# A change to a kernel

A Trainium2 kernel in raw Bass. Each change is traced through the code before it is run; then its result is given, and at the end why.

## The kernel

This version passes the check below. Parts that the changes do not touch are left out, as marked.

~~~python
from contextlib import ExitStack
import concourse.bass as bass
from concourse import mybir
ALU = mybir.AluOpType
ACT = mybir.ActivationFunctionType
F32 = mybir.dt.float32
BF16 = mybir.dt.bfloat16
I32 = mybir.dt.int32
AX_X = mybir.AxisListType.X
# ... lines 10 to 17 stand in the diff
def build_gnn(nc, x, src, dst, edge_type, edge_weight, rel, msg_w, msg_b, upd_w, upd_b, gate_w, gate_b, out):
    N, C = x.shape
    H = C // 2
    E = src.shape[0]
    R = rel.shape[0]
    NB = -(-N // P)
    NBX = NB + 1
    LAST = N - (NB - 1) * P
    ER = max(d for d in range(1, P + 1) if E % d == 0)
    EC = E // ER
    T = -(-((E + NB * (P - 1)) // P) // (DEEP * UNROLL)) * DEEP * UNROLL
    G = T // UNROLL
    PAIRS = G // 2
    ROUNDS = G // DEEP
    RT = max(d for d in range(1, P + 1) if R % d == 0)
    RK = R // RT
    W0 = H + 2
    W1 = C + 2
# ... lines 36 to 43 left out
    CB = C // B4
# ... lines 45 to 51 left out
    assert EC % FB == 0 and C == 2 * P
# ... lines 53 to 59 stand in the diff
            return ctx.enter_context(nc.sbuf_tensor(name, shape, dt))
        def sem(name):
            return ctx.enter_context(nc.semaphore(name))
        bank = [ctx.enter_context(nc.psum_tensor(f"bank{k}", [P, 512], F32)) for k in range(8)]
        nodes = sb("nodes", [P, NBX * C], F32)
        acc0 = sb("acc0", [P, NBX * W0], F32)
# ... lines 66 to 79 stand in the diff
        ident = sb("ident", [P, P], F32)
# ... lines 81 to 135 left out
        gate = sb("gate", [P, RK], F32)
# ... lines 137 to 139 left out
        rg = [ring[:, (2 + q) * UNROLL * W1:(3 + q) * UNROLL * W1] for q in range(2)]
# ... lines 141 to 148 left out
        run_base = ring[:, RING_USED + 2 * C:RING_USED + 2 * C + G]
# ... lines 150 to 156 stand in the diff
        src_block = sb("src_block", [P, UNROLL], I32)
        block_rel = sb("block_rel", [P, UNROLL], F32)
        weight = [sb(f"weight{q}", [P, UNROLL], F32) for q in range(2)]
        block_onehot = [sb(f"block_onehot{q}", [P, UNROLL * NBX], BF16) for q in range(2)]
# ... lines 161 to 171 stand in the diff
        product = [sb(f"product{q}", [P, UNROLL * W1], F32) for q in range(2)]
# ... lines 173 to 178 stand in the diff
        h_rows = product
# ... lines 180 to 223 left out
        run_tables_ready = sem("run_tables_ready")
# ... lines 225 to 232 left out
        pos_ready = sem("pos_ready")
        fb_copied = sem("fb_copied")
# ... lines 235 to 248 stand in the diff
        onehot_ready = sem("onehot_ready")
        not_neg_ready = sem("not_neg_ready")
# ... lines 251 to 261 left out
        rows_done = sem("rows_done")
        rows_ready = sem("rows_ready")
        rows_stored = [sem(f"rows_stored{m}") for m in range(DEEP)]
        idx_ready = sem("idx_ready")
# ... lines 266 to 272 stand in the diff
        run_in = [sem(f"run_in{q}") for q in range(2)]
        run_onehot_ready = sem("run_onehot_ready")
        run_summed = sem("run_summed")
        run_added = sem("run_added")
# ... lines 277 to 295 left out
        h_stored = [sem(f"h_stored{h}") for h in range(2)]
# ... lines 297 to 310 stand in the diff
        summed1 = sem("summed1")
# ... lines 312 to 327 left out
        def tiles(ap, n):
            return ap.rearrange("p (s c) -> p s c", s=n)
        def columns(engine, table, first, n, most):
            _, values = nc.values_load_multi_w_load_instructions(
# ... lines 332 to 338 stand in the diff
            def as_rows(a):
                return a.rearrange("(p c) -> p c", p=ER)
            sp.dma_start(dst_i, as_rows(dst)).then_inc(dst_in, 16)
# ... lines 342 to 352 left out
            for m, w in enumerate((msg_w, upd_w)):
                for o, line in enumerate(blocks(w)):
                    for c, piece in enumerate(line):
                        p0, c0 = (o % 2) * CB, (2 * m + o // 2) * C + c * CB
                        sp.dma_start(w_nat[p0:p0 + CB, c0:c0 + CB], piece).then_inc(weights_in, 16)
            sp.dma_start(tiles(rel_sb[0:RT, :], RK), rel.rearrange("(k p) c -> p k c", p=RT)).then_inc(weights_in, 16)
            sp.dma_start(gate_wb[:, :], gate_w.broadcast_to([P, C])).then_inc(weights_in, 16)
            sp.dma_start(gate_bb[:, :], gate_b.rearrange("(a b) -> a b", b=1).broadcast_to([P, 1])).then_inc(weights_in, 16)
# ... lines 361 to 367 stand in the diff
                    offsets = columns(mybir.EngineType.SP, tile_offset, i * (2 * UNROLL) + q * UNROLL, UNROLL, E)
                    for s in range(UNROLL):
                        sp.dma_start(records[:, ds(i * (8 * UNROLL) + 4 * (q * UNROLL + s), 4)],
# ... lines 371 to 378 stand in the diff
                             ).then_inc(run_in[q], 16)
            sp.wait_ge(run_tables_ready, 2)
# ... lines 381 to 388 left out
            def store_h(g):
                for h, (first, end) in enumerate(PIECES):
                    sp.wait_ge(h_built, g * 2 + (h + 5))
                    sp.dma_start(blocks_of(h_dram, W1, g * BN + first, end - first),
# ... lines 393 to 398 stand in the diff
            with sp.Fori(0, (BATCHES - 1) // 2) as i:
# ... lines 400 to 408 left out
        def _(pool):
# ... lines 410 to 474 left out
            def gather_rows(n, q):
# ... lines 476 to 478 left out
                for s in range(UNROLL):
                    pool.indirect_dma_start(xg[q][:, s * H:(s + 1) * H], None, x_halves,
                                            bass.IndirectOffsetOnAxis(ap=gather_idx[q][:, s:s + 1], axis=0)
                                            ).then_inc(x_gathered[q], 16)
# ... lines 483 to 501 stand in the diff
                for q in range(2):
                    n = i * 2 + (q + 1)
                    pool.wait_ge(idx1_ready, n)
                    pool.wait_ge(product_ready, n)
                    pool.sem_inc(wait_holder, 1)
                    for s in range(UNROLL):
# ... lines 508 to 517 stand in the diff
            act.wait_ge(const_iota, 9)
# ... lines 519 to 527 left out
            def rec_col(i, q, f):
                return records[:, ds(i * (8 * UNROLL) + 4 * UNROLL * q, 4 * UNROLL)].rearrange(
                    "p (s f) -> p s f", f=4)[:, :, f]
            def indices0(i, q, peel=False):
                if not peel:
                    act.wait_ge(x_gathered[q], i * (16 * UNROLL))
                act.activation(gather_idx[q][:, :], rec_col(i, q, 1), ACT.Copy, scale=2.0, bias=1.0).then_inc(idx_ready, 1)
            def columns0(i, q):
                act.wait_ge(rec_in, i * (32 * UNROLL) + 32 * UNROLL)
# ... lines 537 to 542 stand in the diff
            def weigh_rows(k, m, peel=False):
                n, q = k * DEEP + (m + 1), m % 2
# ... lines 545 to 548 left out
                for s in range(UNROLL):
                    scaled = act.mul(out_rows[m][:, s * W0:s * W0 + H], row_out_bank[q][:, s * P:s * P + H],
                                     weight[q][:, s:s + 1])
# ... lines 552 to 560 stand in the diff
# ... lines 561 to 563 left out
            copy_turned_onehot(1, 0)
            for m in range(DEEP):
# ... lines 566 to 577 stand in the diff
                act.wait_ge(weight_ready, n + G)
                act.wait_ge(x_gathered[q], i * (16 * UNROLL) + 16 * UNROLL)
                act.wait_ge(summed, n)
                for s in range(UNROLL):
                    scaled = act.mul(xs[q][:, s * W0:s * W0 + H], xg[q][:, s * H:(s + 1) * H], weight[q][:, s:s + 1])
# ... lines 583 to 594 stand in the diff
                    p0, c0 = (o % 2) * CB, (2 * m + o // 2) * C + c * CB
                    act.mul(w_nat[p0:p0 + CB, c0:c0 + CB], w_nat[p0:p0 + CB, c0:c0 + CB], -1.0).then_inc(negated, 1)
# ... lines 597 to 600 left out
            for k in range(2):
                act.wait_ge(folded, 3 + k)
                act.copy(both_t[:, k * C:(k + 1) * C], bank[6 + k][:, 0:C]).then_inc(fold_ready, 1)
# ... lines 604 to 610 stand in the diff
# ... lines 611 to 635 left out
# ... lines 636 to 642 stand in the diff
                    act.wait_ge(type_onehot_ready, n - 1)
                act.activation(types_bf[:, 0:BY_PE[q] * P], type_bank[:, 0:BY_PE[q] * P], ACT.Copy, scale=1.0, bias=-float(R // 2)
# ... lines 645 to 653 stand in the diff
# ... lines 654 to 691 left out
        def _(dve):
            count = [0]
            def link(ins):
                count[0] += 1
                ins.then_inc(prep, 1)
                dve.wait_ge(prep, count[0])
# ... lines 698 to 754 left out
            TH = T // 2
            off_f = acc1[0:1, 11 * EC:11 * EC + T]
            for k in range(2):
                sl = slice(k * TH, (k + 1) * TH)
                link(dve.tensor_copy(tile_base[:, sl], bank[4 + 2 * k][:, 0:TH]))
                link(dve.scalar_tensor_tensor(out=off_f[:, sl], in0=iota_t[0:1, sl], scalar=float(P),
# ... lines 761 to 769 stand in the diff
                dve.tensor_copy(first_pos[0:ER, :], bank[3][0:ER, 0:NBX]).then_inc(counted, 1)
# ... lines 771 to 773 left out
                with dve.Fori(0, NB) as b:
# ... lines 775 to 783 left out
                    dve.tensor_tensor(work_c, work_c, work_b, ALU.mult).then_inc(counted, 1)
                    dve.wait_ge(counted, base + 4)
# ... lines 786 to 791 stand in the diff
            dve.wait_ge(counted_act, NB - DST_ACT + NB - SRC_ACT)
            dve.tensor_scalar(cum_src[0:ER, SRC_ACT:NB], cum_src_act[0:ER, SRC_ACT:NB], float(EC), 0.5, ALU.add,
                              ALU.mult).then_inc(src_counted, 1)
# ... lines 795 to 798 left out
            def field(i, q, f):
                return records[:, ds(i * (8 * UNROLL) + 4 * UNROLL * q, 4 * UNROLL)].rearrange(
                    "p (s f) -> p s f", f=4)[:, :, f]
            def bcast(ap, n=P):
                return ap.unsqueeze(2).broadcast_to([P, ap.shape[1], n])
            def every(ap, n=UNROLL):
                return ap.unsqueeze(1).broadcast_to([P, n, ap.shape[1]])
# ... lines 806 to 823 stand in the diff
                dve.scalar_tensor_tensor(out=block_rel[:, :], in0=src_block[:, :], scalar=float(NB), in1=valid[q][:, :],
                                         op0=ALU.subtract, op1=ALU.mult).then_inc(block_rel_ready, 1)
# ... lines 826 to 835 left out
            def positions(m, n):
                q = m % 2
                dve.wait_ge(ranked, n)
                dve.tensor_tensor(ranked_sb[:, :], rank_bank[:, 0:UNROLL * NBX], block_onehot[q][:, :],
                                  ALU.mult).then_inc(ranked_copied, 1)
                dve.wait_ge(ranked_copied, n)
# ... lines 842 to 847 stand in the diff
                if following:
                    keys(k * (DEEP // 2) + (m + 1) // 2, 1 - q)
                positions(m, n)
# ... lines 851 to 856 stand in the diff
            for m in range(DEEP):
                forward(0, m, peel=True)
# ... lines 859 to 889 left out
            dve.tensor_reduce(gate_z[0:RT, :], tiles(rel_out[0:RT, :], RK), AX_X, ALU.add).then_inc(gate_lin, 1)
            dve.wait_ge(gate_ready, 1)
# ... lines 892 to 901 stand in the diff
            for m in range(DEEP):
# ... lines 903 to 914 stand in the diff
# ... lines 915 to 930 left out
            def backward(i, q, last=False):
                n = i * 2 + (q + 1)
                following = None if last and q else (i, 1) if q == 0 else (i + 1, 0)
                cols = columns(mybir.EngineType.DVE, sum_col, i * (2 * UNROLL + 2) + q * (UNROLL + 1), UNROLL + 1, NB * W0)
                if following:
                    onehots0(*following)
                add_sums(cols, q, n)
# ... lines 938 to 949 stand in the diff
# ... lines 950 to 1023 left out
                normalise0(0, i * 2 + 3)
# ... lines 1025 to 1039 stand in the diff
                for k in range(RK):
                    eq = dve.tensor_scalar(type_onehot[q][:, k * BY_PE[q] * P:(k + 1) * BY_PE[q] * P],
                                           types_bf[0:RT, 0:BY_PE[q] * P],
                                           iota_type[0:RT, k:k + 1], None, ALU.is_equal)
# ... lines 1044 to 1056 stand in the diff
            def add_sums1(i, q, cols, which):
                n = i * 2 + (q + 1)
                for s in which:
                    here = acc1[:, ds(cols[s], C + 1)]
                    dve.wait_ge(summed1, n * UNROLL + UNROLL + s + 1)
                    dve.wait_ge(acc1_added, n * UNROLL + s)
                    dve.tensor_tensor(here, here, bank[s % SUM_BANKS][:, 0:C + 1], ALU.add).then_inc(acc1_added, 1)
            dve.sem_inc(product_ready, 2)
# ... lines 1065 to 1071 stand in the diff
            dve.wait_ge(acc1_zero, 2)
            dve.wait_ge(tables_ready, 4)
            def edges1(i, last=False):
                for q in range(2):
                    cols = columns(mybir.EngineType.DVE, acc1_col, i * (2 * UNROLL) + q * UNROLL, UNROLL, NB * W1)
                    following = None if last and q else (i, 1) if q == 0 else (i + 1, 0)
# ... lines 1078 to 1085 stand in the diff
                    add_sums1(i, q, cols, range(SUM_BANKS, UNROLL))
# ... lines 1087 to 1128 left out
        def _(pe):
# ... lines 1130 to 1142 left out
            TH = T // 2
# ... lines 1144 to 1181 left out
                count_blocks(q, later_bf, lambda s: (s + 1, UNROLL)).then_inc(ranked, 1)
# ... lines 1183 to 1188 stand in the diff
                for s in range(UNROLL):
# ... lines 1190 to 1196 stand in the diff
                    remaining_edges(1 - q, n - 1)
# ... lines 1198 to 1210 stand in the diff
            pe.wait_ge(run_sel, 1)
# ... lines 1212 to 1217 stand in the diff
            for q in range(2):
                forward(PAIRS - 1, q, last=True)
            def dst_sums(i, q):
                n = i * 2 + (q + 1)
                pe.wait_ge(onehot0_ready, n)
                pe.wait_ge(x_scaled, n + 2)
                pe.wait_ge(acc0_added, n * UNROLL)
                for s in range(UNROLL):
                    mm = pe.matmul(sum_bank[q][s], onehot_w[q][:, s * P:(s + 1) * P], xs[q][:, s * W0:s * W0 + H + 1],
                                   start=True, stop=True)
                mm.then_inc(summed, 1)
            def run_sums(i, q):
                n = i * 2 + (q + 1)
                pe.wait_ge(run_onehot_ready, n)
                pe.wait_ge(run_added, n)
                for j in range(RUN):
                    mm = pe.matmul(run_bank[q], run_onehot[q][:, j * P:(j + 1) * P], run_rows[q][:, j * W0:j * W0 + H + 1],
                                   start=(j == 0), stop=(j == RUN - 1))
                mm.then_inc(run_summed, 1)
            pe.sem_inc(summed, 2)
# ... lines 1238 to 1247 stand in the diff
            for k in range(2):
                for o in range(2):
                    mm = pe.transpose(bank[6 + k][:, o * P:(o + 1) * P],
# ... lines 1251 to 1311 left out
            def edges1(i, types=(True, True), rows=True):
                for q in range(2):
                    n = i * 2 + (q + 1)
# ... lines 1315 to 1321 stand in the diff
                        pe.matmul(bank[s % SUM_BANKS][:, 0:C + 1], onehot_w[q][:, s * P:(s + 1) * P],
                                  product[q][:, s * W1:s * W1 + C + 1], start=True, stop=True).then_inc(summed1, 1)
# ... lines 1324 to 1387 left out
~~~

## The check

Each version is built for the chip and then run in the instruction-level simulator with its race detector on. The run must end, and the outputs must be finite and agree with the reference within bounds. A version can fail by a data race, a semaphore race, a deadlock, NaN or inf, wrong values, a read of memory that it has not written, or a refusal by the build. The simulator fills memory that was never written with NaN and refuses most reads of bytes that still belong to an earlier tile.

## Change 1, to the kernel above

~~~diff
--- before.py
+++ after.py
@@ -10,8 +10,10 @@
 ds = bass.ds
 P = 128
 UNROLL = 4
-BY_DMA = (2, 1)
-BY_PE = tuple(UNROLL - n for n in BY_DMA)
+IN_FORWARD = (2, 1)
+IN_BACKWARD = (1, 1)
+EARLY = tuple(f + b for f, b in zip(IN_FORWARD, IN_BACKWARD))
+BY_PE = tuple(UNROLL - n for n in EARLY)
 SUM_BANKS = 2
 RUN = 5
 DEEP = 4
@@ -53,7 +55,7 @@
     rec_dram = nc.dram_tensor("edge_records", [E + P, 4], F32).ap()
     row_dram = nc.dram_tensor("rows_by_source", [T * P, W0], F32).ap()
     h_dram = nc.dram_tensor("scaled_nodes", [NB * P, W1], F32).ap()
-    r_dram = nc.dram_tensor("gated_relations", [R, W1], F32).ap()
+    r_dram = nc.dram_tensor("early_relation_rows", [G * P, max(EARLY) * W1], F32).ap()
     x_halves = x.rearrange("n (h c) -> (n h) c", h=2)
     with ExitStack() as ctx:
         def sb(name, shape, dt):
@@ -66,14 +68,14 @@
         acc1 = sb("acc1", [P, NBX * W1], F32)
         records = sb("records", [P, T * 4], F32)
         tile_base = sb("tile_base", [P, T], F32)
-        tables0 = sb("tables0", [P, 2 * T + (UNROLL + 1) * G], I32)
-        tile_offset = tables0[0:1, 0:T]
-        node_col = tables0[0:1, T:2 * T]
-        sum_col = tables0[0:1, 2 * T:2 * T + (UNROLL + 1) * G]
+        tile_offset = acc1[0:1, 13 * EC + T:13 * EC + 2 * T].bitcast(I32)
+        node_col = acc1[0:1, 10 * EC:10 * EC + T].bitcast(I32)
+        sum_col = acc1[0:1, 10 * EC + T:10 * EC + T + (UNROLL + 1) * G].bitcast(I32)
+        assert 13 * EC + 2 * T <= NBX * W1 and 10 * EC + T + (UNROLL + 1) * G <= 13 * EC
         acc1_col = acc0[0:1, 2 * BN_C:2 * BN_C + T].bitcast(I32)
-        rel_rest = tables0.bitcast(F32)[0:RT, 0:RK * W1]
-        rel_part = [tables0.bitcast(BF16)[0:RT, (2 + k) * RK * W1:(3 + k) * RK * W1] for k in range(3)]
-        assert 5 * RK * W1 <= 2 * (2 * T + (UNROLL + 1) * G) and R <= 512
+        rel_parts = sb("rel_parts", [P, 3 * RK * W1], BF16)
+        rel_part = [rel_parts[0:RT, k * RK * W1:(k + 1) * RK * W1] for k in range(3)]
+        assert R <= 512
         iota_free = sb("iota_free", [P, P], F32)
         iota_part = sb("iota_part", [P, 1], F32)
         iota_type = sb("iota_type", [P, RK], F32)
@@ -150,7 +152,6 @@
         assert RING_USED + 2 * C + G <= 4 * UNROLL * W1
         onehot = [sb(f"onehot{q}", [P, UNROLL * P], BF16) for q in range(2)]
         onehot_w = [sb(f"onehot_w{q}", [P, UNROLL * P], F32) for q in range(2)]
-        local = [sb(f"local{q}", [P, UNROLL], F32) for q in range(2)]
         not_neg = sb("not_neg", [P, UNROLL], F32)
         valid = [sb(f"valid{q}", [P, UNROLL], F32) for q in range(2)]
         src_int = [sb(f"src_int{q}", [P, UNROLL], I32) for q in range(2)]
@@ -161,11 +162,17 @@
         position = sb("position", [P, UNROLL], F32)
         ranked_sb = sb("ranked_sb", [P, UNROLL * NBX], F32)
         gather_idx = [sb(f"gather_idx{q}", [P, UNROLL], I32) for q in range(2)]
-        type_idx = [sb(f"type_idx{q}", [P, UNROLL], I32) for q in range(2)]
-        type_col = [sb(f"type_col{q}", [P, BY_PE[q]], F32) for q in range(2)]
+        type_col = [sb(f"type_col{q}", [P, UNROLL], F32) for q in range(2)]
         scatter_idx = [sb(f"scatter_idx{m}", [P, UNROLL], I32) for m in range(DEEP)]
-        type_onehot = [rg[q][0:RT, BY_DMA[q] * W1:BY_DMA[q] * W1 + RK * BY_PE[q] * P // 2].bitcast(BF16) for q in range(2)]
+        type_onehot = [rg[q][0:RT, EARLY[q] * W1:EARLY[q] * W1 + RK * BY_PE[q] * P // 2].bitcast(BF16) for q in range(2)]
         assert RK * P // 2 <= W1
+        AT_ONCE = max(IN_FORWARD + IN_BACKWARD)
+        types_early = sb("types_early", [P, AT_ONCE * P], BF16)
+        early_onehot = [acc1[0:RT, 8 * EC + q * RK * AT_ONCE * P // 2:8 * EC + (q + 1) * RK * AT_ONCE * P // 2].bitcast(BF16)
+                        for q in range(2)]
+        assert RK * AT_ONCE * P <= 2 * EC and AT_ONCE <= 2 and max(IN_BACKWARD) <= 1
+        type_bank_forward, type_bank_backward = bank[5], bank[7]
+        row_bank_forward, row_bank_backward = (bank[6], bank[7]), (bank[6],)
         types_bf = onehot[0]
         type_bank = bank[SUM_BANKS]
         row_bank = [[bank[SUM_BANKS + 1 + BY_PE[0] * q + t] for t in range(BY_PE[q])] for q in range(2)]
@@ -173,6 +180,10 @@
         run_onehot = [product[q][:, 0:RUN * P] for q in range(2)]
         assert RK <= UNROLL and RUN * P <= UNROLL * W1
         rel_sb, rel_out = product[0][:, 0:RK * C], product[1][:, 0:RK * W1]
+        rel_rest = product[0][0:RT, 0:RK * W1]
+        kept_forward = [product[q][:, 0:AT_ONCE * W1] for q in range(2)]
+        kept_backward = [product[q][:, RUN * P:RUN * P + W1] for q in range(2)]
+        assert RUN * P + W1 <= UNROLL * W1
         src_sum = acc1[:, 0:NBX * W0]
         y0 = [acc1[:, NBX * W0 + q * BN * C:NBX * W0 + (q + 1) * BN * C] for q in range(2)]
         assert NBX * W0 + 2 * BN * C <= NBX * W1
@@ -235,14 +246,20 @@
         rec_stored = sem("rec_stored")
         rec_ready = sem("rec_ready")
         tables_ready = sem("tables_ready")
-        rel_ready = sem("rel_ready")
         gate_lin = sem("gate_lin")
         gate_ready = sem("gate_ready")
-        rel_stored = sem("rel_stored")
         negated = sem("negated")
         folded = sem("folded")
         fold_ready = sem("fold_ready")
         rec_in = sem("rec_in")
+        early_col_ready = sem("early_col_ready")
+        early_spread = sem("early_spread")
+        early_copied = sem("early_copied")
+        early_onehot_ready = sem("early_onehot_ready")
+        early_rows_done = sem("early_rows_done")
+        early_rows_kept = sem("early_rows_kept")
+        early_rows_stored = [sem(f"early_rows_stored{q}") for q in range(2)]
+        early_rows_in = [sem(f"early_rows_in{q}") for q in range(2)]
         src_int_ready = sem("src_int_ready")
         weight_ready = sem("weight_ready")
         local_ready = sem("local_ready")
@@ -266,7 +283,6 @@
         weight0_ready = sem("weight0_ready")
         x_gathered = [sem(f"x_gathered{q}") for q in range(2)]
         x_scaled = sem("x_scaled")
-        local0_ready = sem("local0_ready")
         onehot0_ready = sem("onehot0_ready")
         summed = sem("summed")
         acc0_added = sem("acc0_added")
@@ -297,14 +313,12 @@
         acc1_zero = sem("acc1_zero")
         idx1_ready = sem("idx1_ready")
         rows_gathered = [sem(f"rows_gathered{q}") for q in range(2)]
-        rel_loaded = sem("rel_loaded")
         rel_split = sem("rel_split")
         type_col_ready = sem("type_col_ready")
         types_spread = sem("types_spread")
         types_copied = sem("types_copied")
         type_onehot_ready = sem("type_onehot_ready")
         rel_rows_ready = sem("rel_rows_ready")
-        local1_ready = sem("local1_ready")
         onehot1_ready = sem("onehot1_ready")
         tile_product_ready = sem("tile_product_ready")
         product_ready = sem("product_ready")
@@ -332,7 +346,9 @@
                 table[0:1, ds(first, n)], engines=(engine,), min_val=0, max_val=most,
                 skip_runtime_bounds_check_because="the tables hold only what most allows")
             return values
-        GATHERED = [16 * (UNROLL + BY_DMA[q]) for q in range(2)]
+        STORES = 2 if IN_BACKWARD[0] else 1
+        assert all((b > 0) == (STORES == 2) for b in IN_BACKWARD)
+        GATHERED = 16 * UNROLL
         block = ctx.enter_context(nc.Block())
         @block.sync
         def _(sp):
@@ -361,7 +377,7 @@
             sp.dma_start(bias_raw[:, :], upd_b.rearrange("(a b) c -> a (b c)", a=1).broadcast_to([P, C])
                          ).then_inc(weights_in, 16)
             sp.dma_start(bias_col[:, :], msg_b.rearrange("(k b) c -> (b c) k", k=2), allow_slow_non_contiguous=True).then_inc(weights_in, 16)
-            sp.wait_ge(tables_ready, 3)
+            sp.wait_ge(tables_ready, 1)
             sp.wait_ge(rec_ready, 1)
             with sp.Fori(0, PAIRS) as i:
                 for q in range(2):
@@ -371,8 +387,6 @@
                                      rec_dram[ds(offsets[s], P), :]).then_inc(rec_in, 16)
                 sp.wait_ge(rec_in, i * (32 * UNROLL) + 32 * UNROLL)
                 sp.sem_inc(wait_holder, 1)
-            sp.wait_ge(rel_ready, 1)
-            sp.dma_start(r_dram.rearrange("(k p) c -> p k c", p=RT), tiles(rel_out[0:RT, :], RK)).then_inc(rel_stored, 16)
             def load_run(i, q):
                 off = sp.value_load(run_offset[0:1, ds(i * 2 + q, 1)], min_val=0, max_val=E)
                 sp.dma_start(run_rows[q], row_dram[ds(off, SPAN), :].rearrange("(p j) c -> p (j c)", j=RUN)
@@ -393,6 +407,13 @@
                                  tiles(h_rows[h][:, 0:(end - first) * W1], end - first)).then_inc(h_stored[h], 16)
             with sp.Fori(0, BATCHES) as g:
                 store_h(g)
+            for q in range(2):
+                sp.wait_ge(early_rows_stored[q], 16 * PAIRS * STORES)
+            with sp.Fori(0, PAIRS) as i:
+                for q in range(2):
+                    sp.wait_ge(product_ready, i * 2 + (q + 1))
+                    sp.dma_start(rg[q][:, 0:EARLY[q] * W1], r_dram[ds((i * 2 + q) * P, P), 0:EARLY[q] * W1]
+                                 ).then_inc(early_rows_in[q], 16)
             def store_out(g, q):
                 sp.wait_ge(out_built, g + 1)
                 sp.dma_start(blocks_of(out[0:(NB - 1) * P, :], C, g * BN, BN), tiles(y_out[q], BN)).then_inc(out_stored[q], 16)
@@ -483,19 +504,6 @@
             with pool.Fori(0, PAIRS) as i:
                 for q in range(2):
                     gather_rows(i * 2 + (q + 1), q)
-            pool.wait_ge(rel_stored, 16)
-            pool.wait_ge(rec_in, 16 * T)
-            pool.wait_ge(rows_done, G)
-            pool.wait_ge(acc0_added, UNROLL * (G + 2))
-            pool.wait_ge(run_added, G + 2)
-            pool.dma_start(tiles(rel_rest, RK), r_dram.rearrange("(k p) c -> p k c", p=RT)).then_inc(rel_loaded, 16)
-            pool.wait_ge(rel_loaded, 16)
-            for k in range(3):
-                pool.tensor_copy(rel_part[k], rel_rest).then_inc(rel_split, 1)
-                pool.wait_ge(rel_split, 2 * k + 1)
-                if k < 2:
-                    pool.tensor_tensor(rel_rest, rel_rest, rel_part[k], ALU.subtract).then_inc(rel_split, 1)
-                    pool.wait_ge(rel_split, 2 * k + 2)
             for h in range(2):
                 pool.wait_ge(h_stored[h], 16 * BATCHES)
             with pool.Fori(0, PAIRS) as i:
@@ -508,10 +516,6 @@
                         pool.indirect_dma_start(hg[q][:, s * W1:(s + 1) * W1], None, h_dram,
                                                 bass.IndirectOffsetOnAxis(ap=gather_idx[q][:, s:s + 1], axis=0)
                                                 ).then_inc(rows_gathered[q], 16)
-                        if s < BY_DMA[q]:
-                            pool.indirect_dma_start(rg[q][:, s * W1:(s + 1) * W1], None, r_dram,
-                                                    bass.IndirectOffsetOnAxis(ap=type_idx[q][:, s:s + 1], axis=0)
-                                                    ).then_inc(rows_gathered[q], 16)
         @block.scalar
         def _(act):
             act.wait_ge(counted, 1)
@@ -537,6 +541,31 @@
                 act.copy(src_int[q][:, :], rec_col(i, q, 1)).then_inc(src_int_ready, 1)
                 act.wait_ge(rows_ready, i * 2 + (q + 1))
                 act.copy(weight[q][:, :], rec_col(i, q, 2)).then_inc(weight_ready, 1)
+            def type_column(i, q, e, first, num):
+                act.wait_ge(early_spread, e)
+                act.copy(type_col[q][:, 0:num], rec_col(i, q, 3)[:, first:first + num]).then_inc(early_col_ready, 1)
+            def copy_early_types(spread, e, num):
+                act.wait_ge(early_spread, e + 2)
+                act.wait_ge(early_onehot_ready, e)
+                act.activation(types_early[:, 0:num * P], spread[:, 0:num * P], ACT.Copy, scale=1.0, bias=-float(R // 2)
+                               ).then_inc(early_copied, 1)
+            def keep_early_rows(banks, kept, g, q, e, stores, first, num):
+                act.wait_ge(early_rows_done, e + 2)
+                if stores is not None:
+                    act.wait_ge(early_rows_stored[q], stores * 16)
+                for t in range(num):
+                    copied = act.copy(kept[q][:, t * W1:(t + 1) * W1], banks[t][:, 0:W1])
+                copied.then_inc(early_rows_kept, 1)
+                act.wait_ge(early_rows_kept, e + 1)
+                act.dma_start(r_dram[ds(g * P, P), first * W1:(first + num) * W1], kept[q][:, 0:num * W1]
+                              ).then_inc(early_rows_stored[q], 16)
+            def keep_forward(k, m, peel=False):
+                g, q = k * DEEP + m, m % 2
+                if peel:
+                    stores = None if m < 2 else m // 2
+                else:
+                    stores = k * (DEEP // 2) + m // 2
+                keep_early_rows(row_bank_forward, kept_forward, g, q, g + 1, stores, 0, IN_FORWARD[q])
             def copy_turned_onehot(n, q):
                 act.wait_ge(onehot_turned_done, n)
                 act.copy(onehot_turned[q][:, :], onehot_turned_bank[q]).then_inc(onehot_turned_copied, 1)
@@ -552,9 +581,21 @@
                 scaled.then_inc(rows_ready, 1)
             def forward(k, m, peel=False, last=False):
                 q = m % 2
-                if not (last and m == DEEP - 1):
+                n = k * DEEP + (m + 1)
+                following = not (last and m == DEEP - 1)
+                if following:
                     columns0(k * (DEEP // 2) + (m + 1) // 2, 1 - q)
-                    copy_turned_onehot(k * DEEP + (m + 2), 1 - q)
+                    if not peel:
+                        type_column(k * (DEEP // 2) + (m + 1) // 2, 1 - q, n + 1, 0, IN_FORWARD[1 - q])
+                if not peel:
+                    if m:
+                        keep_forward(k, m - 1)
+                    else:
+                        keep_forward(k - 1, DEEP - 1)
+                if following:
+                    copy_turned_onehot(n + 1, 1 - q)
+                    if not peel:
+                        copy_early_types(type_bank_forward, n + 1, IN_FORWARD[1 - q])
                 weigh_rows(k, m, peel)
             act.sem_inc(rows_ready, 2)
             act.sem_inc(x_scaled, 2)
@@ -566,12 +607,26 @@
                 forward(0, m, peel=True)
             act.wait_ge(gate_lin, RK + 1)
             act.activation(gate[0:RT, :], gate_z[0:RT, :], ACT.Sigmoid, bias=gate_bb[0:RT, :]).then_inc(gate_ready, 1)
+            act.sem_inc(early_copied, 1)
+            act.sem_inc(early_rows_kept, 1)
+            for m in range(DEEP + 1):
+                type_column(m // 2, m % 2, m + 1, 0, IN_FORWARD[m % 2])
+                copy_early_types(type_bank_forward, m + 1, IN_FORWARD[m % 2])
+                if m > 1:
+                    keep_forward(0, m - 2, peel=True)
             with act.Fori(1, ROUNDS - 1) as k:
                 for m in range(DEEP):
                     forward(k, m)
             for m in range(DEEP):
                 forward(ROUNDS - 1, m, last=True)
-            def backward(i, q, last=False):
+            keep_forward(ROUNDS - 1, DEEP - 1)
+            def early_backward(i, q):
+                type_column(i, q, i * 2 + (q + 1 + G), IN_FORWARD[q], IN_BACKWARD[q])
+                copy_early_types(type_bank_backward, i * 2 + (q + 1 + G), IN_BACKWARD[q])
+            def keep_backward(i, q):
+                keep_early_rows(row_bank_backward, kept_backward, i * 2 + q, q, i * 2 + (q + 1 + G), i + PAIRS,
+                                IN_FORWARD[q], IN_BACKWARD[q])
+            def backward(i, q, first=False, last=False):
                 n = i * 2 + (q + 1)
                 act.wait_ge(x_scaled, n)
                 act.copy(weight[q][:, :], rec_col(i, q, 2)).then_inc(weight_ready, 1)
@@ -583,12 +638,27 @@
                 scaled.then_inc(x_scaled, 1)
                 if not last:
                     indices0(i + 1, q)
+                if STORES == 2:
+                    if q:
+                        keep_backward(i, 0)
+                    elif not first:
+                        keep_backward(i - 1, 1)
+                    if q == 0:
+                        early_backward(i, 1)
+                    elif not last:
+                        early_backward(i + 1, 0)
             act.wait_ge(rows_ready, G + 2)
-            with act.Fori(0, PAIRS - 1) as i:
+            if STORES == 2:
+                early_backward(0, 0)
+            for q in range(2):
+                backward(0, q, first=True)
+            with act.Fori(1, PAIRS - 1) as i:
                 for q in range(2):
                     backward(i, q)
             for q in range(2):
                 backward(PAIRS - 1, q, last=True)
+            if STORES == 2:
+                keep_backward(PAIRS - 1, 1)
             act.wait_ge(weights_in, 16 * (2 * B4 * B4 + 5))
             for m in range(2):
                 for o, c in ((0, 3), (1, 2), (2, 3)):
@@ -604,7 +674,6 @@
             act.wait_ge(folded, 5)
             act.copy(msg_bias[:, :], bank[5][:, 0:C]).then_inc(fold_ready, 1)
             act.sem_inc(h_built, 4)
-            act.wait_ge(rel_stored, 16)
             act.wait_ge(deg_dst_ready, 1)
             act.activation(root_dst[:, :], deg_dst[:, :], ACT.Sqrt).then_inc(root_dst_ready, 1)
             def node_roots(q, n):
@@ -636,7 +705,7 @@
             def type_columns(i, q, peel):
                 if not peel:
                     act.wait_ge(types_spread, i * 2 + (q - 1))
-                act.copy(type_col[q][:, :], rec_col(i, q, 3)[:, BY_DMA[q]:UNROLL]).then_inc(type_col_ready, 1)
+                act.copy(type_col[q][:, 0:BY_PE[q]], rec_col(i, q, 3)[:, EARLY[q]:UNROLL]).then_inc(type_col_ready, 1)
             def copy_types(q, n, peel):
                 act.wait_ge(types_spread, n)
                 if not peel:
@@ -645,9 +714,8 @@
                                ).then_inc(types_copied, 1)
             def indices1(i, q, peel):
                 if not peel:
-                    act.wait_ge(rows_gathered[q], i * GATHERED[q])
-                act.copy(gather_idx[q][:, :], rec_col(i, q, 1))
-                act.copy(type_idx[q][:, :], rec_col(i, q, 3)).then_inc(idx1_ready, 1)
+                    act.wait_ge(rows_gathered[q], i * GATHERED)
+                act.copy(gather_idx[q][:, :], rec_col(i, q, 1)).then_inc(idx1_ready, 1)
             type_columns(0, 0, True)
             indices1(0, 0, True)
             type_columns(0, 1, True)
@@ -761,9 +829,6 @@
                                               in1=bank[5 + 2 * k][0:1, 0:TH], op0=ALU.mult, op1=ALU.add))
             dve.tensor_scalar(tile_offset[:, :], off_f, float(E), None, ALU.min).then_inc(tables_ready, 1)
             dve.wait_ge(tables_ready, 1)
-            dve.tensor_scalar(node_col[:, :], tile_base[0:1, :], float(C) / P, None, ALU.mult).then_inc(tables_ready, 1)
-            dve.tensor_scalar(tiles(sum_col, G)[:, :, 0:UNROLL], tiles(tile_base[0:1, :], G), float(W0) / P, None,
-                              ALU.mult).then_inc(tables_ready, 1)
             unsorted = dve.value_load(disorder[0:1, 0:1], min_val=0, max_val=2 * E)
             with dve.If(unsorted > 0):
                 dve.wait_ge(prep_pe, 5)
@@ -786,6 +851,9 @@
                     dve.tensor_tensor(pos, pos, work_c, ALU.add).then_inc(counted, 1)
                     dve.wait_ge(counted, base + 5)
                 dve.tensor_copy(pos_i, pos).then_inc(pos_ready, 1)
+            dve.tensor_scalar(node_col[:, :], tile_base[0:1, :], float(C) / P, None, ALU.mult).then_inc(tables_ready, 1)
+            dve.tensor_scalar(tiles(sum_col, G)[:, :, 0:UNROLL], tiles(tile_base[0:1, :], G), float(W0) / P, None,
+                              ALU.mult).then_inc(tables_ready, 1)
             for b in range(1, SRC_ACT):
                 link(dve.tensor_scalar(src_count_junk, src_block_bf, float(b), 0.0, ALU.is_lt, ALU.add,
                                        accum_out=cum_src[0:ER, b:b + 1]))
@@ -806,18 +874,18 @@
             def keys(i, q):
                 n = i * 2 + (q + 1)
                 dve.wait_ge(rec_in, i * (32 * UNROLL) + 32 * UNROLL)
-                dve.tensor_tensor(local[q][:, :], field(i, q, 0),
-                                  tile_base[:, ds(i * (2 * UNROLL) + q * UNROLL, UNROLL)],
+                local = field(i, q, 0)
+                dve.tensor_tensor(local, local, tile_base[:, ds(i * (2 * UNROLL) + q * UNROLL, UNROLL)],
                                   ALU.subtract).then_inc(local_ready, 1)
                 dve.wait_ge(local_ready, n)
-                dve.tensor_scalar(not_neg[:, :], local[q][:, :], 0.0, None, ALU.is_ge).then_inc(not_neg_ready, 1)
+                dve.tensor_scalar(not_neg[:, :], local, 0.0, None, ALU.is_ge).then_inc(not_neg_ready, 1)
                 dve.wait_ge(src_int_ready, n)
                 dve.tensor_scalar(src_block[:, :], src_int[q][:, :], P.bit_length() - 1, None,
                                   ALU.arith_shift_right).then_inc(src_block_ready, 1)
-                dve.tensor_tensor(tiles(onehot[q][:, :], UNROLL), every(iota_free[:, :]), bcast(local[q][:, :]),
+                dve.tensor_tensor(tiles(onehot[q][:, :], UNROLL), every(iota_free[:, :]), bcast(local),
                                   ALU.is_equal).then_inc(onehot_ready, 1)
                 dve.wait_ge(not_neg_ready, n)
-                dve.scalar_tensor_tensor(out=valid[q][:, :], in0=local[q][:, :], scalar=float(P), in1=not_neg[:, :],
+                dve.scalar_tensor_tensor(out=valid[q][:, :], in0=local, scalar=float(P), in1=not_neg[:, :],
                                          op0=ALU.is_lt, op1=ALU.mult).then_inc(valid_ready, 1)
                 dve.wait_ge(src_block_ready, n)
                 dve.wait_ge(valid_ready, n)
@@ -842,6 +910,13 @@
                 dve.tensor_reduce(position[:, :], tiles(ranked_sb[:, :], UNROLL), AX_X, ALU.add).then_inc(position_ready, 1)
                 dve.wait_ge(position_ready, n)
                 dve.tensor_copy(scatter_idx[m][:, :], position[:, :]).then_inc(scatter_idx_ready, 1)
+            def early_onehots(q, e, num):
+                dve.wait_ge(early_copied, e + 1)
+                dve.wait_ge(early_rows_done, e)
+                for k in range(RK):
+                    eq = dve.tensor_scalar(early_onehot[q][:, k * num * P:(k + 1) * num * P], types_early[0:RT, 0:num * P],
+                                           iota_type[0:RT, k:k + 1], None, ALU.is_equal)
+                eq.then_inc(early_onehot_ready, 1)
             def forward(k, m, last=False, peel=False):
                 n, q = k * DEEP + (m + 1), m % 2
                 following = not (last and m == DEEP - 1)
@@ -851,6 +926,8 @@
                 if following:
                     source_blocks(1 - q, n + 1)
                     source_keys(k + (m + 1) // DEEP, (m + 1) % DEEP, peel=peel and m < DEEP - 1)
+                    if not peel:
+                        early_onehots(1 - q, n + 1, IN_FORWARD[1 - q])
             keys(0, 0)
             source_blocks(0, 1)
             source_keys(0, 0, peel=True)
@@ -892,10 +969,19 @@
             for k in range(RK):
                 link(dve.tensor_scalar(rel_out[0:RT, k * W1:k * W1 + C], rel_sb[0:RT, k * C:(k + 1) * C],
                                        gate[0:RT, k:k + 1], None, ALU.mult))
-            dve.tensor_copy(tiles(rel_out[0:RT, :], RK)[:, :, C:C + 1].rearrange("p k a -> p (k a)"),
-                            gate[0:RT, :]).then_inc(rel_ready, 1)
+            link(dve.tensor_copy(tiles(rel_out[0:RT, :], RK)[:, :, C:C + 1].rearrange("p k a -> p (k a)"), gate[0:RT, :]))
+            for k in range(3):
+                dve.tensor_copy(rel_part[k], (rel_rest if k else rel_out[0:RT, :])).then_inc(rel_split, 1)
+                dve.wait_ge(rel_split, 2 * k + 1)
+                if k < 2:
+                    dve.tensor_tensor(rel_rest, (rel_rest if k else rel_out[0:RT, :]), rel_part[k],
+                                      ALU.subtract).then_inc(rel_split, 1)
+                    dve.wait_ge(rel_split, 2 * k + 2)
             link(dve.tensor_copy(upd_bias[:, :].rearrange("p (c b) -> p b c", b=B4),
                                  bias_raw[:, :].rearrange("p (b c) -> p b c", b=B4)))
+            dve.sem_inc(early_onehot_ready, 1)
+            for m in range(DEEP + 1):
+                early_onehots(m % 2, m + 1, IN_FORWARD[m % 2])
             with dve.Fori(1, ROUNDS - 1) as k:
                 for m in range(DEEP):
                     forward(k, m)
@@ -903,12 +989,8 @@
                 forward(ROUNDS - 1, m, last=True)
             def onehots0(i, q):
                 n = i * 2 + (q + 1)
-                dve.tensor_tensor(local[q][:, :], field(i, q, 0),
-                                  tile_base[:, ds(i * (2 * UNROLL) + q * UNROLL, UNROLL)],
-                                  ALU.subtract).then_inc(local0_ready, 1)
-                dve.wait_ge(local0_ready, n)
                 dve.wait_ge(summed, n)
-                dve.tensor_tensor(tiles(onehot_w[q][:, :], UNROLL), every(iota_free[:, :]), bcast(local[q][:, :]),
+                dve.tensor_tensor(tiles(onehot_w[q][:, :], UNROLL), every(iota_free[:, :]), bcast(field(i, q, 0)),
                                   ALU.is_equal).then_inc(onehot0_ready, 1)
             def run_onehots(i, q):
                 n = i * 2 + (q + 1)
@@ -938,12 +1020,17 @@
                 if following:
                     run_onehots(*following)
                 add_run(cols, q, n)
+                if following and STORES == 2:
+                    early_onehots(1 - q, n + (G + 1), IN_BACKWARD[1 - q])
             dve.sem_inc(acc0_added, 2 * UNROLL)
             dve.sem_inc(run_added, 2)
             dve.wait_ge(rows_done, G)
-            dve.wait_ge(rel_stored, 16)
+            for q in range(2):
+                dve.wait_ge(early_rows_stored[q], 16 * PAIRS)
             dve.wait_ge(src_sum_zero, 1)
             dve.wait_ge(acc0_zero, 1)
+            if STORES == 2:
+                early_onehots(0, G + 1, IN_BACKWARD[0])
             onehots0(0, 0)
             run_onehots(0, 0)
             with dve.Fori(0, PAIRS - 1) as i:
@@ -1025,15 +1112,10 @@
             dve.tensor_scalar(acc1_col, tile_base[0:1, :], float(W1) / P, None, ALU.mult).then_inc(tables_ready, 1)
             dve.memset(src_sum, 0.0).then_inc(acc1_zero, 1)
             keep_updates((BATCHES - 1) // 2, 0)
-            def locals1(i, q):
-                dve.tensor_tensor(local[q][:, :], field(i, q, 0),
-                                  tile_base[:, ds(i * (2 * UNROLL) + q * UNROLL, UNROLL)],
-                                  ALU.subtract).then_inc(local1_ready, 1)
             def onehots(i, q):
                 n = i * 2 + (q + 1)
-                dve.wait_ge(local1_ready, n)
                 dve.wait_ge(summed1, n * UNROLL)
-                dve.tensor_tensor(tiles(onehot_w[q][:, :], UNROLL), every(iota_free[:, :]), bcast(local[q][:, :]),
+                dve.tensor_tensor(tiles(onehot_w[q][:, :], UNROLL), every(iota_free[:, :]), bcast(field(i, q, 0)),
                                   ALU.is_equal).then_inc(onehot1_ready, 1)
             def type_onehots(q, n):
                 dve.wait_ge(types_copied, n)
@@ -1044,13 +1126,14 @@
                 eq.then_inc(type_onehot_ready, 1)
             def products(i, q):
                 n = i * 2 + (q + 1)
-                dve.wait_ge(rows_gathered[q], i * GATHERED[q] + GATHERED[q])
+                dve.wait_ge(rows_gathered[q], i * GATHERED + GATHERED)
+                dve.wait_ge(early_rows_in[q], i * 16 + 16)
                 dve.wait_ge(summed1, n * UNROLL)
-                dma_rows = slice(0, BY_DMA[q] * W1)
+                dma_rows = slice(0, EARLY[q] * W1)
                 dve.tensor_tensor(product[q][:, dma_rows], hg[q][:, dma_rows], rg[q][:, dma_rows],
                                   ALU.mult).then_inc(tile_product_ready, 1)
                 for t in range(BY_PE[q]):
-                    here = slice((BY_DMA[q] + t) * W1, (BY_DMA[q] + t) * W1 + C + 1)
+                    here = slice((EARLY[q] + t) * W1, (EARLY[q] + t) * W1 + C + 1)
                     dve.wait_ge(rel_rows_ready, i * sum(BY_PE) + (q * BY_PE[0] + t + 1))
                     dve.tensor_tensor(product[q][:, here], hg[q][:, here], row_bank[q][t][:, 0:C + 1],
                                       ALU.mult).then_inc(tile_product_ready if t < BY_PE[q] - 1 else product_ready, 1)
@@ -1065,7 +1148,6 @@
             dve.sem_inc(acc1_added, UNROLL)
             type_onehots(0, 1)
             type_onehots(1, 2)
-            locals1(0, 0)
             onehots(0, 0)
             dve.wait_ge(h_built, 2 * BATCHES + 4)
             dve.memset(acc1[:, NBX * W0:], 0.0).then_inc(acc1_zero, 1)
@@ -1078,8 +1160,6 @@
                     products(i, q)
                     if not last:
                         type_onehots(q, i * 2 + (q + 3))
-                    if following:
-                        locals1(*following)
                     add_sums1(i, q, cols, range(SUM_BANKS))
                     if following:
                         onehots(*following)
@@ -1183,6 +1263,24 @@
             def remaining_edges(q, n):
                 pe.wait_ge(ranked_copied, n)
                 count_blocks(q, upto_bf, lambda s: (0, s))
+            def spread_early_types(spread, q, e, num):
+                pe.wait_ge(early_col_ready, e)
+                pe.wait_ge(early_copied, e)
+                for t in range(num):
+                    mm = pe.matmul(spread[:, t * P:(t + 1) * P], type_col[q][:, t:t + 1].broadcast_to([P, P]), ident[:, :],
+                                   start=True, stop=True)
+                mm.then_inc(early_spread, 1)
+            def early_rows(banks, q, e, num):
+                pe.wait_ge(early_onehot_ready, e + 1)
+                pe.wait_ge(early_rows_kept, e)
+                for t in range(num):
+                    for part in range(3):
+                        for k in range(RK):
+                            c0 = (k * num + t) * P
+                            mm = pe.matmul(banks[t][:, 0:W1], early_onehot[q][:, c0:c0 + P],
+                                           rel_part[part][:, k * W1:(k + 1) * W1], start=(part == 0 and k == 0),
+                                           stop=(part == 2 and k == RK - 1))
+                mm.then_inc(early_rows_done, 1)
             def dst_rows(cols, q, n):
                 pe.wait_ge(onehot_turned_copied, n)
                 pe.wait_ge(rows_ready, n)
@@ -1190,7 +1288,7 @@
                     mm = pe.matmul(row_out_bank[q][:, s * P:(s + 1) * P], onehot_turned[q][:, s * P:(s + 1) * P],
                                    nodes[:, ds(cols[s], H)], start=True, stop=True)
                 mm.then_inc(rows_done, 1)
-            def forward(i, q, last=False, first=False):
+            def forward(i, q, last=False, first=False, early=True):
                 n = i * 2 + (q + 1)
                 cols = columns(mybir.EngineType.PE, node_col, i * (2 * UNROLL) + q * UNROLL, UNROLL, NB * C)
                 if not first:
@@ -1198,13 +1296,15 @@
                 earlier_edges(q, n)
                 if not (last and q):
                     turn_onehots(1 - q, n + 1)
+                    if early:
+                        spread_early_types(type_bank_forward, 1 - q, n + 1, IN_FORWARD[1 - q])
                 dst_rows(cols, q, n)
+                if early:
+                    early_rows(row_bank_forward, q, n, IN_FORWARD[q])
             turn_onehots(0, 1)
-            forward(0, 0, first=True)
-            forward(0, 1)
-            for i in range(1, DEEP // 2):
-                for q in range(2):
-                    forward(i, q)
+            for i in range(DEEP // 2):
+                for q in range(2):
+                    forward(i, q, first=(i == 0 and q == 0), early=False)
             pe.wait_ge(run_counted, 1)
             pe.matmul(bank[5][0:NBX, 8:9], later[0:NBX, 0:NBX], runs[0:NBX, 3:4], start=True,
                       stop=True).then_inc(prep_pe, 1)
@@ -1212,6 +1312,14 @@
             pe.matmul(bank[6][:, 0:G], runs[0:NBX, 7:8].broadcast_to([NBX, P]), in_run, start=True, stop=True)
             pe.matmul(bank[7][:, 0:G], runs[0:NBX, 5:6].broadcast_to([NBX, P]), in_run, start=True,
                       stop=True).then_inc(prep_pe, 1)
+            pe.wait_ge(rel_split, 5)
+            pe.wait_ge(run_tables_ready, 2)
+            pe.sem_inc(early_spread, 2)
+            pe.sem_inc(early_rows_done, 2)
+            spread_early_types(type_bank_forward, 0, 1, IN_FORWARD[0])
+            for m in range(DEEP):
+                spread_early_types(type_bank_forward, (m + 1) % 2, m + 2, IN_FORWARD[(m + 1) % 2])
+                early_rows(row_bank_forward, m % 2, m + 1, IN_FORWARD[m % 2])
             with pe.Fori(DEEP // 2, PAIRS - 1) as i:
                 for q in range(2):
                     forward(i, q)
@@ -1238,10 +1346,21 @@
             pe.sem_inc(run_summed, 2)
             pe.wait_ge(ones_set, 6)
             pe.wait_ge(rows_ready, G + 2)
-            with pe.Fori(0, PAIRS) as i:
-                for q in range(2):
-                    dst_sums(i, q)
-                    run_sums(i, q)
+            def backward(i, q, last=False):
+                n = i * 2 + (q + 1)
+                if STORES == 2 and not (last and q):
+                    spread_early_types(type_bank_backward, 1 - q, n + (G + 1), IN_BACKWARD[1 - q])
+                dst_sums(i, q)
+                run_sums(i, q)
+                if STORES == 2:
+                    early_rows(row_bank_backward, q, n + G, IN_BACKWARD[q])
+            if STORES == 2:
+                spread_early_types(type_bank_backward, 0, G + 1, IN_BACKWARD[0])
+            with pe.Fori(0, PAIRS - 1) as i:
+                for q in range(2):
+                    backward(i, q)
+            for q in range(2):
+                backward(PAIRS - 1, q, last=True)
             pe.wait_ge(acc0_added, UNROLL * (G + 2))
             pe.wait_ge(run_added, G + 2)
             pe.wait_ge(negated, 6)
@@ -1315,7 +1434,7 @@
                     pe.wait_ge(onehot1_ready, n)
                     for s in range(UNROLL):
                         if s < UNROLL - 1:
-                            pe.wait_ge(tile_product_ready, i * sum(BY_PE) + (q * BY_PE[0] + 1 + max(0, s - BY_DMA[q] + 1)))
+                            pe.wait_ge(tile_product_ready, i * sum(BY_PE) + (q * BY_PE[0] + 1 + max(0, s - EARLY[q] + 1)))
                         else:
                             pe.wait_ge(product_ready, n + 2)
                         pe.wait_ge(acc1_added, n * UNROLL + (s - SUM_BANKS + 1))
~~~

### Trace

1. Inventory.
 - `BY_DMA` becomes `IN_FORWARD=(2,1)`, `IN_BACKWARD=(1,1)`, `EARLY=(3,2)`, and `BY_PE=(1,2)`.
 - `r_dram` becomes [G*P, 3*W1].
 - `tables0` goes: `tile_offset`, `node_col` and `sum_col` move into `acc1` row 0.
 - `rel_parts` is new, and `rel_rest` moves to `product[0]`.
 - `local` goes, so field 0 of `records` is rewritten in place.
 - `types_early` and `early_onehot` are new, the latter in `acc1` at 8*EC. Banks 5, 6 and 7 get new tenants, and `kept_*` sit in `product`.
 - Eight early semaphore names are new. `rel_ready`, `rel_stored`, `rel_loaded`, `local0_ready` and `local1_ready` go.
 - SP loads `rg`. Pool loses the split and the relation gathers.
 - ACT, DVE and PE gain early steps in forward and backward.

2. Records in place. `keys` waits `rec_in` for pair i, subtracts into field 0, and waits `local_ready` n before reading. Each (i,q) has its own 16 columns and `keys` runs once per (i,q), so nothing is subtracted twice. `onehots0` and `onehots` then read the difference. ACT reads only fields 1 to 3, which are other bytes. Values stay right.

3. Tables in `acc1`. `off_f` at 11*EC is consumed before `sum_col` is written, since `dve.wait_ge(tables_ready, 1)` stands between. `node_col` and `sum_col` are now written after the `If`. Does `sum_col`, or `early_onehot` at 8*EC, meet `src_sum = acc1[:, 0:NBX*W0]` in backward? That needs 8*EC >= 130*NBX, while the assert needs 13*EC+2*T <= 258*NBX. Both can hold: EC=288, NBX=17, T=304 gives 2304 >= 2210 and 4352 <= 4386. The window is narrow and no printed assert states the first condition. N and E are not printed, so this stays a risk. The offset 8*EC rather than 0 suits that separation.

4. Relation parts. `rel_out` is completed with `link`. Part 0 is copied (`rel_split` 1), then rest = `rel_out` - part into `product[0]`, whose `rel_sb` has been read by linked ops. The chain reaches 5, and PE waits `rel_split` 5 before its first early matmul. The unused column C+1 of `rel_out` was already stored whole before, and its initialiser is left out.

5. Early counts, with e from 1.
 - PE seeds `early_spread` and `early_rows_done` with 2. ACT seeds `early_copied` and `early_rows_kept` with 1. DVE seeds `early_onehot_ready` with 1.
 - Spread e waits `early_copied` >= e, so copy e-1 has read the bank.
 - Copy e waits spread e+2 and onehot e, so onehot e-1 has read `types_early`.
 - Onehot e waits copied e+1 and rows e, so rows e-2 have read that half.
 - Rows e waits onehot e+1 and kept e, so keep e-1 has left the banks.
 - Keep e waits rows e+2.
 Every buffer is guarded both ways.

6. Peel by hand. PE runs spread 1, then (spread 2, rows 1), (3,2), (4,3), (5,4). ACT runs copies 1, 2, 3, keep 1, copy 4, keep 2, copy 5, keep 3. DVE runs onehots 1 to 5. Rows 2 needs keep 1, which needs copy 3, which needs spread 3, issued before rows 2. Onehot 5 needs rows 3, which needs keep 2, done before copy 5. In the loop at n=5, PE does spread 6 and rows 5, while ACT does column 6, keep 4 and copy 6. The numbers join and no cycle appears.

7. Last forward trip. At n=G, ACT, DVE and PE all skip e=G+1, and ACT then keeps e=G. Backward spread G+1 into bank 7 waits for column G+1, issued after all forward keeps. Bank 7 was read for e=G-1, and rows G waited kept >= G. Bank 6 is guarded by kept >= G+1. Where `sum_bank` and `run_bank` lie is left out.

8. Backward. In trip n, ACT does keep n-1 and then early n+1. PE does spread n+1, sums n, rows n. DVE does onehot n+1 after `add_run`. Rows n needs keep n-1, done in ACT's trip n. Copy n+1 needs onehot n, from DVE's trip n-1. ACT's last trips keep (PAIRS-2,1), (PAIRS-1,0) and finally (PAIRS-1,1). All 2G are covered.

9. Stores. Before reusing `kept[q]`, ACT waits `stores*16`: forward g//2, backward i+PAIRS. So only one store per semaphore is in flight. That matches the Trainium skill's DMA page, which says two in flight could fill each other's count. The DMA follows `act.wait_ge(early_rows_kept, e + 1)`. `run_onehots` overlaps `kept_forward`, and DVE first waits 16*PAIRS on both. `kept_backward` at 640:898 lies past `run_onehot`'s 640 columns.

10. Does `h_rows = product` overwrite a backward store still being read? No wait for the full count of `early_rows_stored` precedes the node phase. The overlap needs a piece above 640 columns, that is three blocks. `NBX*W0 + 2*BN*C <= NBX*W1` gives BN <= 4 for NBX near 17 to 19, and two pieces of two blocks give 516 columns. `PIECES` is left out, so a smaller doubt stays.

11. Loads. SP waits 16*PAIRS*2 on both semaphores before reading `r_dram`. Columns for q=0 are 0:2 plus 2:3, for q=1 0:1 plus 1:2, all of `EARLY[q]`. Each load waits `product_ready` n with seed 2, so product n-2 is finished. DVE waits `early_rows_in` 16*i+16. `type_onehot` starts at `EARLY[q]*W1`, disjoint from the load.

12. Products. For q=0, `tile_product_ready` rises by 1 and the waits for s=0..2 ask base+1. For q=1 it rises by 2, and s=2 asks base+2. The last tile uses `product_ready`. `row_bank` is bank 3 and banks 4, 5, apart from banks 0 to 2. The removed Pool waits guarded the old `tables0` overlay, which no longer exists. `h_stored` still gates the gathers.

13. Weighing. The printed protocol closes in counts, order and layout. The riskiest new access is `early_onehot` and `sum_col` in `acc1` beside `src_sum`, which no printed line closes. Next comes `kept_backward` under `h_rows`, closed only by the size bound on BN. No printed line leads to a certain failure, so a pass is forecast, with a race as the main alternative.

Verdict before the run: it passes the check (chance of passing: 70 in 100).

### Result

The version failed with a data race.

~~~text
RaceCondition: Single-core race (core 0)
WRITE(product0) without proper synchronization with prior op READ(product0) that updates early_rows_stored0 to 3520, but this WRITE only waited on early_rows_stored0 >= 3504. The prior op is SDMA packets on HWDGE queue of Activation (qActDynamicHW) engines 0,1,2,3,4,5,6,7,8,9,10,11,12,13,14,15 (#438 on engine 0).
Prior Instruction I-1473 : ACT DMACopy wait:S[early_rows_kept]>=440 out=[dt.float32@early_relation_rows_set+21598212:[[774, 128], [1, 258]]] in=[dt.float32@product0_set+640:[[1032, 128], [1, 258]]] queue=qActDynamicHW mode=Copy oob_is_err=True cce_op=AluOpType.bypass single_packet=False ant_dge_precooked=True  update:S[early_rows_stored0]+=16
Current Instruction I-1510 : ACT Activation out=[dt.float32@product0_set+516:[[1032, 128], [1, 256]]] in=[dt.float32@acc1_set+7012:[[12900, 128], [1, 256]], 0, dt.float32@rroots0_set+4:[[14, 128], [1, 1]], 0] func=ActivationFunctionType.Identity 
~~~

## Trying a fix

Step 10 found this: `STORES` is 2 and 3520 is 16 * 110 * 2, so I-1473 is the last backward store for q=0, reading `product0` columns 640 to 897. I-1510, ACT's `h_rows` write, covers 516 to 771. A wait for the full count is owed, on DVE too.

~~~diff
--- before.py
+++ after.py
@@ -675,4 +675,6 @@
             act.copy(msg_bias[:, :], bank[5][:, 0:C]).then_inc(fold_ready, 1)
             act.sem_inc(h_built, 4)
+            for q in range(2):
+                act.wait_ge(early_rows_stored[q], 16 * PAIRS * STORES)
             act.wait_ge(deg_dst_ready, 1)
             act.activation(root_dst[:, :], deg_dst[:, :], ACT.Sqrt).then_inc(root_dst_ready, 1)
@@ -1023,4 +1025,7 @@
                 if following and STORES == 2:
                     early_onehots(1 - q, n + (G + 1), IN_BACKWARD[1 - q])
+                if not following:
+                    for h in range(2):
+                        dve.wait_ge(early_rows_stored[h], 16 * PAIRS * STORES)
             dve.sem_inc(acc0_added, 2 * UNROLL)
             dve.sem_inc(run_added, 2)
~~~

ACT has issued every store before its new waits, so they end, and no node-phase write can meet a store. DVE waits only after its last `add_run`, when onehot 2G is already issued, so no cycle should form; its final trip is likely called with `last=True`. The remaining risk is a fault that this one hid in `acc1` or in the new `rg` loads, which makes a pass likely but not certain. Chance of passing: 80 in 100.

The patched version passed the check.

The run confirms that the reported race is gone; the patched version was not run on a chip. The ACT wait cures it, giving up overlap of ACT's node phase with the last stores. "on DVE too" guesses at left-out lines: the printed later DVE writes, in `products`, already follow the stores through `early_rows_in`. That hunk was not tested alone and may be extra order; the same ACT waits directly after its `keep_backward(PAIRS - 1, 1)`, where the last store has been issued, would also serve.

## Why change 1 failed

The deciding rule is from the Trainium skill's DMA page: the full semaphore count shows that a transfer has finished, and issuing it does not. Before the change `act.wait_ge(rel_stored, 16)` kept ACT off `product` during the old store. On a chip nothing orders this read before the write, so the hazard is real: a late read would put node data into the early relation rows. Whether it strikes in practice was not run.

The trace in hindsight. Step 10 had the right buffer and the missing wait, though it named no engine, and then reduced them to a smaller doubt. It took "BN <= 4 for NBX near 17 to 19", reusing sizes supposed in step 3, and assumed pieces of two blocks. The message gives 12900 / 258 = 50 for NBX, so the cited assert allows BN up to 12. The printed buffer, `UNROLL * W1` = 1032, holds four blocks, and a third already passes 640.

Of the removed waits, step 12 discussed those on Pool. It said that they guarded the old `tables0` overlay, which is false for `pool.wait_ge(rel_stored, 16)`: that one held Pool's read of `r_dram` until SP's store had landed. Both that store and that read are gone, so this slip did not decide the result. The diff also deletes ACT's wait on `rel_stored`, directly after `act.sem_inc(h_built, 4)`, and gives the new stores none in its place. Step 11's SP wait guards the reloads and does not hold ACT before its node phase. Step 13's claim that the printed protocol closes was therefore false for the stores out of `product`.

Step 3's open doubt about `src_sum` closes with the message's sizes. PAIRS = 110 gives T = 880, and with NB = 49 that needs E of at least 104497, so EC is at least 817, and 8*EC is at least 6536, above `NBX*W0` = 6500.

Step 3 also noted that `node_col` and `sum_col` are written after the `If`, but did not ask whether the `If`'s last copy, which signals `pos_ready`, had finished. Where `pos` and `pos_i` lie is not printed. The patched version passed with no wait added there, so the run shows no fault, and whether the bytes can meet stays open.

To carry over. When a change adds DMA stores out of a shared buffer and deletes an engine's wait on an older store, check that each later write that can meet the stored bytes is ordered after the full count of every new store that reads them, using the buffer's whole capacity where the real extent is unknown. The writer may wait itself or depend on another engine that has waited; a wait elsewhere on which it does not depend does not serve.
